# A change to a kernel

A Trainium2 kernel in raw Bass. Each change is traced through the code before it is run; then its result is given, and at the end why.

## The inputs

The reference program's inputs, by name, type and shape:

~~~text
L0_attn_x: float32 [4, 1024, 128]
L0_attn_qkv_w: float32 [384, 128]
L0_attn_proj_w: float32 [128, 128]
L0_attn_proj_b: float32 [128]
L0_attn_slopes: float32 [16]
L0_ffn_gate: float32 [8, 128]
L0_ffn_corr_bias: float32 [8]
L0_ffn_w1: float32 [8, 64, 64]
L0_ffn_w2: float32 [8, 64, 64]
L0_ffn_fc1_w: float32 [64, 128]
L0_ffn_fc2_w: float32 [128, 64]
L0_ffn_up_w: float32 [512, 128]
L0_ffn_down_w: float32 [128, 512]
~~~

## The kernel

This version passes the check below. Parts that the changes do not touch are left out, as marked.

~~~python
from contextlib import ExitStack
import numpy as np
import concourse.bass as bass
from concourse import mybir
F32 = mybir.dt.float32
F32R = mybir.dt.float32r
BF16 = mybir.dt.bfloat16
ALU = mybir.AluOpType
ACT = mybir.ActivationFunctionType
AX = mybir.AxisListType
P = 128
BATCH, SEQ, DIM = 4, 1024, 128
HEADS = 16
HD = DIM // HEADS
# ... lines 15 to 21 left out
CHUNK = 512
TILES = CHUNK // P
CHUNKS = BATCH * SEQ // CHUNK
HALVES = SEQ // CHUNK
GH = 4
HG = HEADS // GH
NGRP = BATCH * HG
KT = SEQ // P
PARTS = 3
# ... lines 31 to 33 left out
QK_ROWS = PARTS * PARTS * HD
SHIFT_ROW = QK_ROWS
PLAIN_K = SHIFT_ROW + PARTS
BIAS_ROW = 96
BIAS_ROWS = PARTS + KT * PARTS + PARTS
# ... lines 39 to 43 left out
UNITS = KT * GH
ROUTE_STEPS = 15
QKV_COL = P
ROT_COL = QKV_COL + 3 * DIM
IN_COL = ROT_COL + 2 * DIM
W_COLS = IN_COL + HIDDEN
class Chunk:
    def __init__(self, pair, k):
# ... lines 52 to 55 left out
        self.seen = self.batch + 1
        self.loads_ahead = not (isinstance(self.n, int) and self.n + 2 >= CHUNKS)
        self.at_least = self.n if isinstance(pair, int) else 2 + k
# ... lines 59 to 66 left out
        body(Chunk(pair, 1), False)
    body(Chunk(BATCH - 1, 0), False)
    body(Chunk(BATCH - 1, 1), True)
    tail(Chunk(BATCH - 1, 1))
def shape_constants():
    c = {}
    inv = (1.0 / np.float32(10000.0) ** (np.arange(0, HD, 2, dtype=np.float32) / np.float32(HD))).astype(np.float32)
    ang = (np.arange(SEQ, dtype=np.float32)[None, :] * inv[:, None]).astype(np.float32)
    rows = np.arange(P) % HD % HALF
    cos, sin = np.cos(ang.astype(np.float64))[rows], np.sin(ang.astype(np.float64))[rows]
    c["rope"] = np.stack([cos * SCALE, sin * SCALE, cos, sin], 1).astype(np.float32)
    pos = np.arange(SEQ)
    block, r = pos // P, pos % P
    part = np.arange(BIAS_ROWS) % PARTS
    kside, qside = np.zeros((BIAS_ROWS, SEQ)), np.zeros((BIAS_ROWS, SEQ))
    kside[:PARTS], qside[:PARTS] = r, 1.0
    for j in range(KT):
        at = PARTS * (1 + j)
        kside[at:at + PARTS] = P * (block - j)
        qside[at:at + PARTS] = block == j
    kside[-PARTS:], qside[-PARTS:] = 1.0, -r
    c["biasrows"] = np.stack([qside, kside], 1).astype(np.float32)
    sel = np.zeros((BIAS_ROWS, 2, 4), np.float32)
    for row in range(BIAS_ROWS):
        last = row >= BIAS_ROWS - PARTS
        sel[row, 0, 3 if last else part[row]] = 1.0
        sel[row, 1, part[row] if last else 3] = 1.0
    c["biassel"] = sel.reshape(BIAS_ROWS, 8)
    key, query = np.arange(P)[:, None], np.arange(P)[None, :]
    c["diag"] = np.stack([np.minimum(key - query, 0), np.minimum(query - key, 0)], 1).astype(np.float32)
    tri = np.tril(np.ones((EXPERTS, EXPERTS), np.float32), -1)
    c["earlier"] = np.broadcast_to(tri.reshape(1, -1), (P, EXPERTS * EXPERTS)).copy()
    c["ident"] = np.eye(P, dtype=np.float32)
    c["headsum"] = (np.arange(P)[:, None] // HD == np.arange(HEADS)[None, :]).astype(np.float32)
    return c
def program(nc, io, consts, out):
    ctx = ExitStack()
    with ctx:
        def sb(name, shape, dt=F32):
            return ctx.enter_context(nc.sbuf_tensor(name, shape, dt))
        def sem(name):
            return ctx.enter_context(nc.semaphore(name))
        x1_dram = nc.dram_tensor("x1_scratch", [BATCH * SEQ, DIM], F32)
        part_dram = [nc.dram_tensor(f"{n}_parts", [PARTS, BATCH * DIM, SEQ], BF16) for n in "qk"]
        shift_dram = nc.dram_tensor("shift_parts", [PARTS, BATCH * HEADS, SEQ], BF16)
        v_dram = nc.dram_tensor("v_scratch", [NGRP, P, KT, GH * VW], F32)
        o_dram = nc.dram_tensor("o_scratch", [BATCH * HEADS, VW, SEQ], F32)
        x_tiles = io["L0_attn_x"].rearrange("b (h t p) c -> (b h) p t c", p=P, t=TILES)
        x1_tiles = x1_dram[:, :].rearrange("(n t p) c -> n p t c", p=P, t=TILES)
        out_tiles = out.rearrange("b (h t p) c -> (b h) p t c", p=P, t=TILES)
        part_chunk = [d[:, :].rearrange("a (b c) (h t) -> b h c a t", b=BATCH, h=HALVES) for d in part_dram]
        part_group = [d[:, :].rearrange("a (g j d) t -> g a d j t", j=GH, d=HD) for d in part_dram]
        shift_group = shift_dram[:, :, :].rearrange("a (g j) t -> g a j t", j=GH)
        shift_heads = shift_dram[:, :, :].rearrange("a (b h) t -> a h b t", b=BATCH)
        shift_rows = shift_dram[:, :, :].rearrange("a (g j) (q r) -> g (j q) a r", j=GH, r=P)
        v_chunk = v_dram[:, :, :, :].rearrange("(b g) p (h k) c -> b h p g (k c)", b=BATCH, h=HALVES)
        v_group = v_dram[:, :, :, :]
        o_group = o_dram[:, :, :].rearrange("(g j) r t -> g j r t", j=GH)
        rden_dram = nc.dram_tensor("rden_scratch", [BATCH * HEADS, SEQ], F32)
        den_batch = o_dram[:, :, :].rearrange("(b j) r (e t) -> b j e r t", b=BATCH, t=P)[:, :, :, HD, :]
        rden_batch = rden_dram[:, :].rearrange("(b j) (e t) -> b j e t", b=BATCH, t=P)
        rden_chunk = rden_dram[:, :].rearrange("(b j) (h t) -> b h j t", b=BATCH, h=HALVES)
        o_chunk = o_dram[:, :, :].rearrange("(b j) r (h t) -> b h j r t", b=BATCH, h=HALVES)
        ident = sb("ident", [P, P])
        earlier = sb("earlier", [P, EXPERTS, EXPERTS])
        corr = sb("corr", [P, EXPERTS])
        proj_bias = sb("proj_bias", [P, DIM])
        w_hi = sb("w_hi", [P, W_COLS], F32R)
        w_lo = sb("w_lo", [P, W_COLS], F32R)
        w_out = sb("w_out", [P, HT, DIM])
        proj_t = sb("proj_t", [P, DIM])
        headsum = sb("headsum", [P, HEADS], BF16)
        norm_max = sb("norm_max", [HEADS, 2, CHUNKS])
        bound_ok = sb("bound_ok", [1, 1], mybir.dt.int32)
        head_scale = sb("head_scale", [P, BATCH * HEADS, 3])
        diag = sb("diag", [P, 2, P])
        bias_rows = sb("bias_rows", [P, 2, SEQ], BF16)
        bias_sel = sb("bias_sel", [P, 8])
        x_ln = sb("x_ln", [P, 2, TILES, DIM])
        rope = sb("rope", [P, 4, SEQ])
# ... lines 147 to 162 stand in the diff
            def tmp(name, shape, dt=F32):
                return own.enter_context(nc.sbuf_tensor(name, shape, dt))
            raw_up = tmp("raw_up", [P, ST, DIM])
            raw_w1 = tmp("raw_w1", [P, 4, LATENT])
            raw_w2 = tmp("raw_w2", [LATENT, EXPERTS, INTER])
            raw_fc1 = tmp("raw_fc1", [LATENT, DIM])
            raw_fc2 = tmp("raw_fc2", [P, LATENT])
            raw_down = tmp("raw_down", [P, SHARED])
            raw_gate = tmp("raw_gate", [EXPERTS, DIM])
            raw_qkv = tmp("raw_qkv", [P, 3, DIM])
            raw_proj = tmp("raw_proj", [P, DIM])
            w_all = tmp("w_all", [P, W_COLS])
            w1_t = tmp("w1_t", [LATENT, EXPERTS * INTER])
            fc2_t = tmp("fc2_t", [LATENT, DIM])
            headsum_f32 = tmp("headsum_f32", [P, HEADS])
            bias_f32 = tmp("bias_f32", [P, 2, SEQ])
            slope8 = tmp("slope8", [P, BATCH * HEADS])
            part_hi = tmp("part_hi", [P, BATCH * HEADS], BF16)
            part_mid = tmp("part_mid", [P, BATCH * HEADS], BF16)
            part_low = tmp("part_low", [P, BATCH * HEADS], BF16)
            rest1 = tmp("rest1", [P, BATCH * HEADS])
            rest2 = tmp("rest2", [P, BATCH * HEADS])
            bank = [own.enter_context(nc.psum_tensor(f"prep{i}", [P, CHUNK], F32)) for i in range(8)]
            prep_mm, prep_cp, prep_v = sem("prep_mm"), sem("prep_cp"), sem("prep_v")
            shared_in, w_whole, hi_ready = sem("shared_in"), sem("w_whole"), sem("hi_ready")
            known = IN_COL + SHARED
            gate_cols, qkv_cols, rot_cols = w_all[:, 0:P], w_all[:, QKV_COL:ROT_COL], w_all[:, ROT_COL:IN_COL]
            slopes = io["L0_attn_slopes"].rearrange("(a h) -> a h", a=1)
            br = slice(BIAS_ROW, FULL_K)
            fold_loads = [
                (ident[:, :], consts["ident"]),
                (raw_w1[:, :, :], io["L0_ffn_w1"].rearrange("(t e) i l -> (e i) t l", e=2)),
                (raw_w2[:, :, :], io["L0_ffn_w2"].rearrange("e l i -> l e i")),
                (raw_fc1[:, :], io["L0_ffn_fc1_w"]),
                (raw_fc2[:, :], io["L0_ffn_fc2_w"]),
            ]
            loads = [
                (raw_up[:, :, :], io["L0_ffn_up_w"].rearrange("(t p) c -> p t c", p=P)),
                (raw_down[:, :], io["L0_ffn_down_w"]),
                (raw_gate[:, :], io["L0_ffn_gate"]),
                (raw_qkv[:, :, :], io["L0_attn_qkv_w"].rearrange("(s p) c -> p s c", p=P)),
                (raw_proj[:, :], io["L0_attn_proj_w"]),
            ]
            table_loads = [
                (earlier[:, :, :], consts["earlier"].rearrange("p (a b) -> p a b", a=EXPERTS)),
                (corr[:, :], io["L0_ffn_corr_bias"].rearrange("(a h) -> a h", a=1).broadcast_to([P, EXPERTS])),
                (proj_bias[:, :], io["L0_attn_proj_b"].rearrange("(a h) -> a h", a=1).broadcast_to([P, DIM])),
                (slope8[:, :].rearrange("p (b h) -> p b h", b=BATCH), slopes.unsqueeze(1).broadcast_to([P, BATCH, HEADS])),
                (diag[:, :, :], consts["diag"]),
                (headsum_f32[:, :], consts["headsum"]),
                (bias_f32[br, :, :], consts["biasrows"]),
                (bias_sel[br, :], consts["biassel"]),
            ]
            @block.sync
            def _(sp):
                for dst, src in fold_loads:
                    sp.dma_start(dst, src).then_inc(f_loaded, 16)
                for dst, src in loads:
                    sp.dma_start(dst, src).then_inc(c_loaded, 16)
                for dst, src in table_loads:
                    sp.dma_start(dst, src).then_inc(t_loaded, 16)
                for n in range(2):
                    sp.dma_start(x_ln[:, n], x_tiles[n]).then_inc(ln_loaded[n], 16)
                sp.dma_start(rope[:, :, :], consts["rope"]).then_inc(rope_loaded, 16)
            @block.gpsimd
            def _(pool):
                for i in range(2):
                    nc.gpsimd.memset(q_op[i][64:BIAS_ROW], 0.0)
                    nc.gpsimd.memset(k_op[i][64:BIAS_ROW], 1.0)
                nc.gpsimd.memset(ones[:, :], 1.0)
            @block.scalar
            def _(act):
                act.wait_ge(prep_mm, 2)
                def copy(dst, src):
                    return nc.scalar.activation(dst, src, ACT.Copy)
                copy(w_all[:, IN_COL:known], bank[0][:, :]).then_inc(shared_in, 1)
                copy(w_out[:, 0:ST, :], bank[2][:, :].rearrange("p (t n) -> p t n", n=DIM))
                copy(proj_t[:, :], bank[7][:, 0:P])
                act.wait_ge(shared_in, 1)
                act.wait_ge(w_whole, 1)
# ... lines 243 to 269 left out
            def _(dve):
# ... lines 271 to 314 left out
                v.tensor_copy(w_out[:, ST:HT, :], bank[6][:, :].rearrange("p (t n) -> p t n", n=DIM))
# ... lines 316 to 321 left out
        token_pass(nc, sem, 1, locals())
        bound_shift(nc, sem, locals())
        exact_maxima(nc, sem, locals())
        attention(nc, sem, locals())
        token_pass(nc, sem, 2, locals())
def token_pass(nc, sem, number, env):
# ... lines 328 to 333 left out
    with ExitStack() as own:
        def sb(name, shape, dt=F32):
            return own.enter_context(nc.sbuf_tensor(f"p{number}_{name}", shape, dt))
        def ps(name, shape):
            return own.enter_context(nc.psum_tensor(f"p{number}_{name}", shape, F32))
        def s(name):
            return sem(f"p{number}_{name}")
        x = sb("x", [P, 2, TILES, DIM])
# ... lines 342 to 347 left out
        xn = sb("xn", [P, TILES, DIM])
        xn_t = sb("xn_t", [P, 2, 2, CHUNK], F32R)
        logit_t = sb("logit_t", [P, CHUNK])
# ... lines 351 to 367 left out
        relu = sb("relu", [P, HT, CHUNK])
        squared = sb("squared", [P, RT, CHUNK])
        hid = sb("hid", [P, HT, CHUNK])
        res = sb("res", [P, TILES, DIM])
        ps_t = ps("ps_t", [P, CHUNK])
        ps_g = ps("ps_g", [P, CHUNK])
        ps_h = ps("ps_h", [P, 2, CHUNK])
        ps_c = ps("ps_c", [P, CHUNK])
        ps_o = ps("ps_o", [P, TILES, DIM])
        ps_q = ps("ps_q", [P, 2, CHUNK])
# ... lines 378 to 388 left out
        if first:
            xn2 = sb("xn2", [P, TILES, DIM])
            xn2_t = sb("xn2_t", [P, 2, CHUNK], F32R)
            x_ln, ln_loaded, rope, rope_loaded = env["x_ln"], env["ln_loaded"], env["rope"], env["rope_loaded"]
            turn_a = sb("turn_a", [P, 2, CHUNK])
            turn_b = sb("turn_b", [P, 2, CHUNK])
            roped = sb("roped", [P, 2, CHUNK])
            left = sb("left", [P, 2, CHUNK])
            squares = sb("squares", [P, 2, CHUNK], BF16)
            parts = sb("parts", [P, 2, PARTS, CHUNK], BF16)
            v_ext = sb("v_ext", [P, HG, TILES, GH * VW])
# ... lines 400 to 406 left out
        else:
            x_in, o_in, rden, in_loaded = env["x_in"], env["o_in"], env["rden"], env["in_loaded"]
            x_biased = sb("x_biased", [P, TILES, DIM])
            o_norm = sb("o_norm", [P, CHUNK])
# ... lines 411 to 414 left out
        def _(sp):
            def load(c):
                if first:
                    sp.dma_start(x_ln[:, c.half], env["x_tiles"][c.n]).then_inc(ln_loaded[c.half], 16)
# ... lines 419 to 459 left out
        def _(pe):
# ... lines 461 to 528 left out
            def qkv(c):
                pe.wait_ge(xt2_ready, c.n + 1)
                for i, col in enumerate((QKV_COL, ROT_COL, QKV_COL + DIM, ROT_COL + DIM)):
# ... lines 532 to 537 left out
                for t in range(TILES):
                    col = QKV_COL + 2 * DIM
                    for i, (part, w) in enumerate(((0, w_hi), (1, w_hi), (0, w_lo))):
                        last = nc.tensor.matmul(ps_q[:, 0, t * P:(t + 1) * P], xn2_t[:, part, t * P:(t + 1) * P],
                                                w[:, col:col + DIM], start=(i == 0), stop=(i == 2))
                last.then_inc(v_made, 1)
            def norms(c):
# ... lines 545 to 547 left out
                for side in range(2):
                    last = nc.tensor.matmul(ps_q[0:HEADS, side, :], headsum[:, :], squares[:, side, :],
# ... lines 550 to 591 left out
        def _(act):
# ... lines 593 to 679 left out
            def tail(c):
                if first:
                    fill_bias_rows(on_scalar(nc), env, env["head_scale"], (env["q_op"][0], env["k_op"][0]))
# ... lines 683 to 742 left out
        def _(dve):
            v = nc.vector
            def moments(src, which, step, n):
# ... lines 746 to 758 left out
                v.tensor_scalar(var_in[:, which, :], var_n[:, which, :], 1.0 / DIM, EPS, ALU.mult,
# ... lines 760 to 768 left out
            def normalise_o(c):
                dve.wait_ge(in_loaded[c.half], 48 * c.seen)
# ... lines 771 to 773 left out
                v.tensor_tensor(o_norm[:, :], o_in[:, c.half, :], rden[:, c.half, :], ALU.mult).then_inc(o_ready, 1)
                v.tensor_tensor(x_biased[:, :, :], x_in[:, c.half],
                                proj_bias[:, :].unsqueeze(1).broadcast_to([P, TILES, DIM]),
                                ALU.add).then_inc(merged, 1)
            def merge(c):
# ... lines 779 to 782 left out
                v.tensor_tensor(x[:, c.half], x_biased[:, :, :], ps_q[:, 0, :].rearrange("p (t c) -> p t c", c=DIM),
# ... lines 784 to 796 left out
            def norm_source(c):
                return x_ln[:, c.half] if first else x[:, c.half]
            def norm_moments(c):
                if first:
                    dve.wait_ge(ln_loaded[c.half], 16 * c.seen)
# ... lines 802 to 877 left out
            def residual(c):
                dve.wait_ge(ffn_made, c.n + 1)
                if first:
                    dve.wait_ge(x_loaded[c.half], 16 * c.seen)
# ... lines 882 to 888 left out
            def rotary_products(c):
                at = slice(c.half * CHUNK, (c.half + 1) * CHUNK)
                for side in range(2):
                    if side == 1 and c.at_least >= 1:
                        dve.wait_ge(k_sum, c.n)
                    for i, dst in enumerate((turn_a, turn_b)):
                        dve.wait_ge(qk_made, 4 * c.n + 2 * side + i + 1)
                        v.tensor_tensor(dst[:, side, :], ps_q[:, i, :], rope[:, 2 * side + i, at],
# ... lines 897 to 913 left out
            def largest_norms(c):
                dve.wait_ge(norms_made, c.n + 1)
                v.tensor_reduce(env["norm_max"][:, :, bass.ds(c.n, 1)].rearrange("h s c -> h (s c)"), ps_q[0:HEADS, :, :],
# ... lines 917 to 942 left out
                for m in range(RT):
                    scale(c, m)
                    if first and c.at_least >= 1:
                        for t in ((0, 1), (2,), (3,), ())[m]:
                            norm2(c.next(-1), t)
                    if m == 1 and not end:
                        take_low(c.next())
                if first and c.loads_ahead:
                    norm_moments(c.next(2))
                if first and c.at_least >= 1:
                    take_low2(c.next(-1))
                    rotary_products(c.next(-1))
                if not first and c.loads_ahead:
                    normalise_o(c.next(2))
                if not end:
                    route(c.next())
                if first and c.loads_ahead:
                    norm_centre(c.next(2))
                if first and c.at_least >= 1:
                    rotary_q(c.next(-1))
                residual(c)
            def tail(c):
                if first:
                    largest_norms(c.next(-1))
                    for t in range(TILES):
                        norm2(c, t)
                    take_low2(c)
                    rotary_products(c)
                    rotary_q(c)
                    largest_norms(c)
            in_chunks(dve, lead, body, tail)
def load_merge(sp, env, c):
    half, loaded = c.half, env["in_loaded"][c.half]
    sp.dma_start(env["x_in"][:, half], env["x1_tiles"][c.n]).then_inc(loaded, 16)
    sp.dma_start(env["o_in"][:, half], env["o_chunk"][c.batch, half][:, 0:HD, :]).then_inc(loaded, 16)
    sp.dma_start(env["rden"][:, half], env["rden_chunk"][c.batch, half].unsqueeze(1)
                 .broadcast_to([HEADS, HD, CHUNK])).then_inc(loaded, 16)
def load_sums(sp, env, batch):
    sp.dma_start(env["den_all"][:, batch], env["den_batch"][batch]).then_inc(env["den_loaded"], 16)
def reciprocals(nc, dve, env, batch):
    dve.wait_ge(env["den_loaded"], 16 * max(batch + 1, BATCH - 1))
    nc.vector.reciprocal(env["den_rec"][:, batch], env["den_all"][:, batch]).then_inc(env["den_turned"], 1)
def store_reciprocals(sp, env, batch):
    sp.wait_ge(env["den_turned"], batch + 1)
    sp.dma_start(env["rden_batch"][batch], env["den_rec"][:, batch]).then_inc(env["den_stored"], 16)
def load_parts(sp, env, group, q_op, k_op, loaded):
    for a in range(PARTS):
        for b in range(PARTS):
            at = HD * (PARTS * a + b)
            sp.dma_start(q_op[at:at + HD], env["part_group"][0][group, b]).then_inc(loaded, 16)
            sp.dma_start(k_op[at:at + HD], env["part_group"][1][group, a]).then_inc(loaded, 16)
PART_LOADS = 2 * PARTS * PARTS
def on_vector(nc):
    return lambda out, in_, factor: nc.vector.tensor_scalar(out, in_, factor, None, ALU.mult)
def on_scalar(nc):
    return lambda out, in_, factor: nc.scalar.activation(out, in_, ACT.Copy, scale=factor)
def fill_bias_row(multiply, env, now, ops, n):
    br = slice(BIAS_ROW, FULL_K)
    j, side = divmod(n, 2)
    return multiply(ops[side][br, j, :], env["bias_rows"][br, side, :], now[br, j, 1 + side:2 + side])
def fill_bias_rows(multiply, env, now, ops):
    for n in range(2 * GH):
        last = fill_bias_row(multiply, env, now, ops, n)
    return last
def pieces(limit):
    cuts = sorted({0, CHUNK, SEQ, limit})
    return [(lo, hi, hi <= limit) for lo, hi in zip(cuts, cuts[1:])]
def bound_shift(nc, sem, env):
    norm_max, bound_ok, ident = env["norm_max"], env["bound_ok"], env["ident"]
    ones = env["ones"]
    with ExitStack() as own:
        def sb(name, shape, dt=F32):
            return own.enter_context(nc.sbuf_tensor(f"bs_{name}", shape, dt))
        product = sb("product", [HEADS, BATCH])
        both = sb("both", [HEADS, 2, BATCH])
        bound = sb("bound", [HEADS, BATCH])
        half = sb("half", [HEADS, BATCH])
        within = sb("within", [HEADS, BATCH])
        all_within = sb("all_within", [HEADS, 1])
        minus = sb("minus", [HEADS, BATCH])
# ... lines 1023 to 1029 stand in the diff
        rows = [(a, b) for a in range(PARTS) for b in range(BATCH)]
        def widen(multiply, a, b):
            return multiply(shift[:, a, b, :], ones[:, :], part[:, a, b:b + 1])
        block = own.enter_context(nc.Block())
        @block.gpsimd
        def _(pool):
            nc.gpsimd.memset(half[:, :], 0.5).then_inc(half_set, 1)
            pool.wait_ge(half_set, 1)
            pool.wait_ge(step, 2)
            nc.gpsimd.tensor_tensor(bound[:, :], product[:, :], half[:, :], ALU.pow).then_inc(rooted, 1)
        @block.tensor
        def _(pe):
            pe.wait_ge(judged, 1)
            nc.tensor.transpose(ps[0:1, 0:HEADS], all_within[:, :], ident[0:HEADS, 0:HEADS]).then_inc(turned, 1)
        @block.vector
        def _(dve):
            v = nc.vector
            v.tensor_reduce(both[:, :, :], norm_max[:, :, :].rearrange("h s (b c) -> h s b c", c=HALVES),
                            AX.X, ALU.max).then_inc(step, 1)
            dve.wait_ge(step, 1)
            v.tensor_tensor(product[:, :], both[:, 0, :], both[:, 1, :], ALU.mult).then_inc(step, 1)
            dve.wait_ge(rooted, 1)
            v.tensor_scalar(within[:, :], bound[:, :], SHIFT_LIMIT, None, ALU.is_le).then_inc(step, 1)
            dve.wait_ge(step, 3)
            v.tensor_reduce(all_within[:, :], within[:, :], AX.X, ALU.min).then_inc(judged, 1)
            v.tensor_scalar(minus[:, :], bound[:, :], -1.0, None, ALU.mult).then_inc(step, 1)
            dve.wait_ge(step, 4)
            v.tensor_copy(hi[:, :], minus[:, :]).then_inc(step, 1)
            dve.wait_ge(step, 5)
            v.tensor_copy(part[:, 0, :], hi[:, :])
            v.tensor_tensor(left[:, :], minus[:, :], hi[:, :], ALU.subtract).then_inc(step, 1)
            dve.wait_ge(step, 6)
            v.tensor_copy(mid[:, :], left[:, :]).then_inc(step, 1)
            dve.wait_ge(step, 7)
            v.tensor_copy(part[:, 1, :], mid[:, :])
            v.tensor_tensor(part[:, 2, :], left[:, :], mid[:, :], ALU.subtract).then_inc(step, 1)
            dve.wait_ge(step, 8)
            for a, b in rows[3:]:
                last = widen(on_vector(nc), a, b)
            last.then_inc(ready, 1)
            dve.wait_ge(turned, 1)
            v.tensor_reduce(bound_ok[:, :], ps[0:1, 0:HEADS], AX.X, ALU.min).then_inc(step, 1)
        @block.scalar
        def _(act):
            act.wait_ge(step, 8)
            for a, b in rows[:3]:
                last = widen(on_scalar(nc), a, b)
            last.then_inc(ready, 1)
        @block.sync
        def _(sp):
# ... lines 1080 to 1085 stand in the diff
    with ExitStack() as own:
        def sb(name, shape, dt=F32):
            return own.enter_context(nc.sbuf_tensor(f"mx_{name}", shape, dt))
        def s(name):
            return sem(f"mx_{name}")
        q_op, k_op = env["q_op"][1], env["k_op"][1]
        now = sb("now", [P, 2, GH, 3])
        largest = sb("largest", [P, UNITS])
        largest_t = sb("largest_t", [UNITS, P])
        rest = sb("rest", [UNITS, P])
        shift = sb("shift", [UNITS, PARTS, P], BF16)
        scores = own.enter_context(nc.psum_tensor("mx_scores", [P, 2, SEQ], F32))
        ps_t = own.enter_context(nc.psum_tensor("mx_ps_t", [P, CHUNK], F32))
# ... lines 1099 to 1104 stand in the diff
            with sp.If(sp.value_load(bound_ok[0:1, 0:1], min_val=0, max_val=1) == 0):
                sp.wait_ge(env["shift_stored"], 16 * PARTS)
                load_parts(sp, env, 0, q_op, k_op, loaded)
                with sp.Fori(0, NGRP - 1) as g:
                    sp.wait_ge(scores_made, UNITS * (g + 1))
                    load_parts(sp, env, g + 1, q_op, k_op, loaded)
                    sp.wait_ge(shift_ready, g + 1)
                    sp.dma_start(env["shift_rows"][g], shift[:, :, :]).then_inc(shift_stored, 16)
# ... lines 1113 to 1118 stand in the diff
                with pe.Fori(0, NGRP) as g:
                    pe.wait_ge(loaded, 16 * PART_LOADS * (g + 1))
                    pe.wait_ge(bias_set, g + 1)
                    for j in range(GH):
                        for qt in range(KT):
                            u = KT * j + qt
                            pe.wait_ge(reduced, UNITS * g + u + 1)
                            for lo, hi, behind in pieces(qt * P):
                                rows = FULL_K if behind else PLAIN_K
                                last = nc.tensor.matmul(scores[:, u % 2, lo:hi], q_op[0:rows, j, qt * P:(qt + 1) * P],
                                                        k_op[0:rows, j, lo:hi], start=True, stop=True)
                            last.then_inc(scores_made, 1)
                    pe.wait_ge(reduced, UNITS * (g + 1) + 2)
                    nc.tensor.transpose(ps_t[0:UNITS, 0:P], largest[:, :], ident[:, :]).then_inc(turned, 1)
        @block.vector
        def _(dve):
            with dve.If(dve.value_load(bound_ok[0:1, 0:1], min_val=0, max_val=1) == 0):
                v = nc.vector
                v.memset(largest[:, :], 0.0).then_inc(reduced, 2)
                def fill(g, par):
                    v.tensor_copy(now[:, par], head_scale[:, bass.ds(GH * g, GH), :]).then_inc(now_set, 1)
                    dve.wait_ge(now_set, g + 1)
                    fill_bias_rows(on_vector(nc), env, now[:, par], (q_op, k_op)).then_inc(bias_set, 1)
                def group(g, par, end):
                    for j in range(GH):
                        for qt in range(KT):
                            u = KT * j + qt
                            dve.wait_ge(scores_made, UNITS * g + u + 1)
                            block_at = scores[:, u % 2, qt * P:(qt + 1) * P]
                            v.scalar_tensor_tensor(out=block_at, in0=diag[:, 1, :],
                                                   scalar=now[:, par, j, 0:1], in1=block_at,
                                                   op0=ALU.mult, op1=ALU.add).then_inc(diag_added, 1)
                            dve.wait_ge(diag_added, UNITS * g + u + 1)
                            v.tensor_reduce(largest[:, u:u + 1], scores[:, u % 2, :], AX.X, ALU.max).then_inc(reduced, 1)
                    if not end:
                        fill(g + 1, 1 - par)
                    dve.wait_ge(turned, g + 1)
                    v.tensor_scalar(largest_t[:, :], ps_t[0:UNITS, 0:P], -1.0, None, ALU.mult).then_inc(part_step, 1)
                    dve.wait_ge(part_step, 4 * g + 1)
                    if not isinstance(g, int) or g >= 1:
                        dve.wait_ge(shift_stored, 16 * g)
                    v.tensor_copy(shift[:, 0, :], largest_t[:, :]).then_inc(part_step, 1)
                    dve.wait_ge(part_step, 4 * g + 2)
                    v.tensor_tensor(rest[:, :], largest_t[:, :], shift[:, 0, :], ALU.subtract).then_inc(part_step, 1)
                    dve.wait_ge(part_step, 4 * g + 3)
                    v.tensor_copy(shift[:, 1, :], rest[:, :]).then_inc(part_step, 1)
                    dve.wait_ge(part_step, 4 * g + 4)
                    v.tensor_tensor(shift[:, 2, :], rest[:, :], shift[:, 1, :], ALU.subtract).then_inc(shift_ready, 1)
                fill(0, 0)
                group(0, 0, False)
                with dve.Fori(0, NGRP // 2 - 1) as pair:
                    group(2 * pair + 1, 1, False)
                    group(2 * pair + 2, 0, False)
                group(NGRP - 1, 1, True)
def attention(nc, sem, env):
    diag, head_scale = env["diag"], env["head_scale"]
    with ExitStack() as own:
        def sb(name, shape, dt=F32):
            return own.enter_context(nc.sbuf_tensor(f"at_{name}", shape, dt))
        def s(name):
            return sem(f"at_{name}")
        q_op, k_op = env["q_op"], env["k_op"]
        now = sb("now", [P, 2, GH, 3])
        v_op = [sb(f"v_op{i}", [P, KT, GH * VW]) for i in range(2)]
        weights = sb("weights", [P, PSTEPS, GH, SEQ])
        o_out = sb("o_out", [P, SEQ])
        start = sb("start", [1, 3])
        scores = own.enter_context(nc.psum_tensor("at_scores", [P, SLOTS, SEQ], F32))
        acc = own.enter_context(nc.psum_tensor("at_acc", [P, SEQ], F32))
        qk_loaded, v_loaded = env["qk_loaded"], [s("v_loaded0"), s("v_loaded1")]
        now_set, bias_set = s("now_set"), s("bias_set")
        scores_made, diag_added = s("scores_made"), s("diag_added")
        slots_free = s("slots_free")
        steps_free = s("steps_free")
        o_ready, o_stored = s("o_ready"), s("o_stored")
        block = own.enter_context(nc.Block())
        def in_groups(eng, body):
            body(0, 0, 0, False)
            with eng.Fori(0, NGRP // 2 - 1) as pair:
                body(2 * pair + 1, 1, pair, False)
                body(2 * pair + 2, 0, pair + 1, False)
# ... lines 1200 to 1219 stand in the diff
                for par in range(2):
                    g = 2 * pair + par
                    sp.wait_ge(scores_made, UNITS * (g + 1))
                    load(g + 2, par)
                    sp.wait_ge(steps_free, KT * (g + 1) + PSTEPS)
                    load_v(g + 2, par)
                    store(g)
            for b in range(BATCH - 1):
                load_sums(sp, env, b)
            store(NGRP - 2)
            for b in range(BATCH - 1):
                store_reciprocals(sp, env, b)
            sp.wait_ge(env["den_stored"], 16 * (BATCH - 1))
            load_merge(sp, env, Chunk(0, 0))
            load_merge(sp, env, Chunk(0, 1))
            store(NGRP - 1)
            sp.wait_ge(o_stored, 16 * GH * NGRP + 1)
        @block.gpsimd
        def _(pool):
            nc.gpsimd.memset(start[:, 0:1], 0.0).then_inc(slots_free, SLOTS)
            nc.gpsimd.memset(start[:, 1:2], 0.0).then_inc(steps_free, PSTEPS)
            nc.gpsimd.memset(start[:, 2:3], 0.0).then_inc(o_stored, 1)
        @block.tensor
        def _(pe):
# ... lines 1244 to 1250 stand in the diff
                pe.wait_ge(slots_free, UNITS * g + before)
                for lo, hi, ahead in pieces((kt + 1) * P):
                    rows = PLAIN_K if ahead else FULL_K
                    last = nc.tensor.matmul(scores[:, u % SLOTS, lo:hi], k_op[par][0:rows, j, kt * P:(kt + 1) * P],
                                            q_op[par][0:rows, j, lo:hi], start=True, stop=True)
                last.then_inc(scores_made, 1)
            def weigh(g, par, seen, kt, half):
                if half == 0:
                    pe.wait_ge(slots_free, SLOTS + UNITS * g + GH * (kt + 1))
                    if kt == 0:
                        pe.wait_ge(v_loaded[par], 16 * (seen + 1))
                if kt == 0:
                    pe.wait_ge(o_ready, 2 * g + 1 + half)
                cols = slice(half * CHUNK, (half + 1) * CHUNK)
                for j in range(GH):
                    last = nc.tensor.matmul(acc[32 * j:32 * j + VW, cols], v_op[par][:, kt, VW * j:VW * (j + 1)],
                                            weights[:, kt % PSTEPS, j, cols], start=(kt == 0), stop=(kt == KT - 1))
                if half == 1:
                    last.then_inc(steps_free, 1)
            def body(g, par, seen, end):
                def ahead(kt, j):
                    if kt < KT:
                        score(g, par, seen, GH * kt + j)
                    elif not end:
                        score(g + 1, 1 - par, seen + par, GH * (kt - KT) + j)
                for kt in range(KT):
                    ahead(kt + 1, 2)
                    weigh(g, par, seen, kt, 0)
                    ahead(kt + 1, 3)
                    ahead(kt + 2, 0)
                    weigh(g, par, seen, kt, 1)
                    ahead(kt + 2, 1)
            for u in range(GH + 2):
                score(0, 0, 0, u)
            in_groups(pe, body)
        @block.vector
        def _(dve):
            v = nc.vector
            def take_scales(g, par):
                v.tensor_copy(now[:, par], head_scale[:, bass.ds(GH * g, GH), :]).then_inc(now_set, 1)
            def read_acc(g, half):
                if half == 0:
                    dve.wait_ge(steps_free, KT * (g + 1) + PSTEPS)
                    dve.wait_ge(o_stored, 16 * GH * g + 1)
                cols = slice(half * CHUNK, (half + 1) * CHUNK)
                v.tensor_copy(o_out[:, cols], acc[:, cols]).then_inc(o_ready, 1)
            def body(g, par, seen, end):
                for u in range(UNITS):
                    kt, j = divmod(u, GH)
                    if u in (GH + 1, GH + 2) and (not isinstance(g, int) or g > 0):
                        read_acc(g - 1, u - GH - 1)
                    dve.wait_ge(scores_made, UNITS * g + u + 1)
                    block_at = scores[:, u % SLOTS, kt * P:(kt + 1) * P]
                    v.scalar_tensor_tensor(out=block_at, in0=diag[:, 0, :], scalar=now[:, par, j, 0:1],
                                           in1=block_at, op0=ALU.mult, op1=ALU.add).then_inc(diag_added, 1)
                    if u == FILL_FROM - 1 and not end:
                        take_scales(g + 1, 1 - par)
                    if end and u % FILL_FROM == FILL_FROM - 1 and u // FILL_FROM < BATCH - 1:
                        reciprocals(nc, dve, env, u // FILL_FROM)
                    n = (u - FILL_FROM) // 2
                    if u >= FILL_FROM and u % 2 == 0 and n < 2 * GH and not end:
                        if n == 0:
                            dve.wait_ge(now_set, g + 2)
                        row = fill_bias_row(on_vector(nc), env, now[:, 1 - par], (q_op[1 - par], k_op[1 - par]), n)
                        if n == 2 * GH - 1:
                            row.then_inc(bias_set, 1)
            v.memset(acc[:, :], 0.0).then_inc(o_ready, 2)
            take_scales(0, 0)
            dve.wait_ge(now_set, 1)
            in_groups(dve, body)
            read_acc(NGRP - 1, 0)
            read_acc(NGRP - 1, 1)
        @block.scalar
        def _(act):
            with act.Fori(0, NGRP) as g:
                for u in range(UNITS):
                    kt, j = divmod(u, GH)
                    if j == 0:
                        act.wait_ge(steps_free, KT * g + kt + 1)
                    act.wait_ge(diag_added, UNITS * g + u + 1)
# ... lines 1331 to 1335 left out
def kernel(**inputs):
# ... lines 1337 to 1347 left out
    out = nc.dram_tensor("out_0_dram", (BATCH, SEQ, DIM), F32, kind="ExternalOutput").ap()
# ... lines 1349 to 1351 left out
~~~

## The check

Each version is built for the chip and then run in the instruction-level simulator with its race detector on. The run must end, and the outputs must be finite and agree with the reference within bounds. A version can fail by a data race, a semaphore race, a deadlock, NaN or inf, wrong values, a read of memory that it has not written, or a refusal by the build. The simulator fills memory that was never written with NaN and refuses most reads of bytes that still belong to an earlier tile.

## Change 1, to the kernel above

~~~diff
--- before.py
+++ after.py
@@ -147,16 +147,15 @@
         q_op = [sb(f"q_op{i}", [P, GH, SEQ], BF16) for i in range(2)]
         k_op = [sb(f"k_op{i}", [P, GH, SEQ], BF16) for i in range(2)]
         ones = sb("ones", [HEADS, SEQ], BF16)
-        x_in = sb("x_in", [P, 2, TILES, DIM])
-        o_in = sb("o_in", [P, 2, CHUNK])
-        rden = sb("rden", [P, 2, CHUNK])
-        den_all = sb("den_all", [P, BATCH, P])
-        den_rec = sb("den_rec", [P, BATCH, P])
+        bound_rows = sb("bound_rows", [HEADS, PARTS, BATCH, SEQ], BF16)
+        x_in = x_ln
+        o_in, rden = (rope[:, i, :].rearrange("p (h t) -> p h t", h=HALVES) for i in range(2))
+        den_all, den_rec = (rope[:, 2 + i, 0:BATCH * P].rearrange("p (b t) -> p b t", b=BATCH) for i in range(2))
         ln_loaded, rope_loaded = [sem("ln_loaded0"), sem("ln_loaded1")], sem("rope_loaded")
         qk_loaded = [sem("qk_loaded0"), sem("qk_loaded1")]
         in_loaded = [sem("in_loaded0"), sem("in_loaded1")]
         den_loaded, den_turned, den_stored = sem("den_loaded"), sem("den_turned"), sem("den_stored")
-        shift_stored = sem("shift_stored")
+        shift_stored, first_shift = sem("shift_stored"), sem("first_shift")
         w_ready = sem("w_ready")
         f_loaded, c_loaded, t_loaded = sem("f_loaded"), sem("c_loaded"), sem("t_loaded")
         with nc.Block() as block, ExitStack() as own:
@@ -1023,7 +1022,7 @@
         left = sb("left", [HEADS, BATCH])
         hi, mid = sb("hi", [HEADS, BATCH], BF16), sb("mid", [HEADS, BATCH], BF16)
         part = sb("part", [HEADS, PARTS, BATCH])
-        shift = sb("shift", [HEADS, PARTS, BATCH, SEQ], BF16)
+        shift = env["bound_rows"]
         ps = own.enter_context(nc.psum_tensor("bs_ps", [P, CHUNK], F32))
         step, rooted, turned = sem("bs_step"), sem("bs_rooted"), sem("bs_turned")
         half_set, ready, judged = sem("bs_half_set"), sem("bs_ready"), sem("bs_judged")
@@ -1080,6 +1079,9 @@
             load_parts(sp, env, 0, env["q_op"][0], env["k_op"][0], env["qk_loaded"][0])
             sp.wait_ge(ready, 2)
             for a in range(PARTS):
+                row = env["q_op"][0][SHIFT_ROW + a:SHIFT_ROW + a + 1]
+                sp.dma_start(row, shift[0:GH, a, 0, :]).then_inc(env["first_shift"], 16)
+            for a in range(PARTS):
                 sp.dma_start(env["shift_heads"][a], shift[:, a]).then_inc(env["shift_stored"], 16)
 def exact_maxima(nc, sem, env):
     ident, diag, head_scale, bound_ok = env["ident"], env["diag"], env["head_scale"], env["bound_ok"]
@@ -1099,6 +1101,7 @@
         loaded, now_set, bias_set = s("loaded"), s("now_set"), s("bias_set")
         scores_made, diag_added, reduced = s("scores_made"), s("diag_added"), s("reduced")
         turned, part_step, shift_ready, shift_stored = s("turned"), s("part_step"), s("shift_ready"), s("shift_stored")
+        replaced = s("replaced")
         block = own.enter_context(nc.Block())
         @block.sync
         def _(sp):
@@ -1113,6 +1116,9 @@
                 sp.wait_ge(shift_ready, NGRP)
                 sp.dma_start(env["shift_rows"][NGRP - 1], shift[:, :, :]).then_inc(shift_stored, 16)
                 sp.wait_ge(shift_stored, 16 * NGRP)
+                sp.wait_ge(env["first_shift"], 16 * PARTS)
+                sp.dma_start(env["q_op"][0][SHIFT_ROW:PLAIN_K], env["shift_group"][0]).then_inc(replaced, 16)
+                sp.wait_ge(replaced, 16)
         @block.tensor
         def _(pe):
             with pe.If(pe.value_load(bound_ok[0:1, 0:1], min_val=0, max_val=1) == 0):
@@ -1200,20 +1206,17 @@
             body(NGRP - 1, 1, NGRP // 2 - 1, True)
         @block.sync
         def _(sp):
-            def load_shift(g, par):
-                sp.dma_start(q_op[par][SHIFT_ROW:PLAIN_K], env["shift_group"][g]).then_inc(qk_loaded[par], 16)
             def load(g, par):
                 load_parts(sp, env, g, q_op[par], k_op[par], qk_loaded[par])
-                load_shift(g, par)
+                sp.dma_start(q_op[par][SHIFT_ROW:PLAIN_K], env["shift_group"][g]).then_inc(qk_loaded[par], 16)
             def load_v(g, par):
                 sp.dma_start(v_op[par][:, :, :], env["v_group"][g]).then_inc(v_loaded[par], 16)
             def store(g):
                 sp.wait_ge(o_ready, 2 * g + 4)
                 for j in range(GH):
                     sp.dma_start(env["o_group"][g, j], o_out[32 * j:32 * j + VW, :]).then_inc(o_stored, 16)
+            load_v(0, 0)
             sp.wait_ge(env["shift_stored"], 16 * PARTS)
-            load_shift(0, 0)
-            load_v(0, 0)
             load(1, 1)
             load_v(1, 1)
             with sp.Fori(0, NGRP // 2 - 1) as pair:
@@ -1244,7 +1247,11 @@
             def score(g, par, seen, u):
                 kt, j = divmod(u, GH)
                 if u == 0:
-                    pe.wait_ge(qk_loaded[par], 16 * (PART_LOADS + 1) * (seen + 1))
+                    if isinstance(g, int) and g == 0:
+                        pe.wait_ge(qk_loaded[0], 16 * PART_LOADS)
+                        pe.wait_ge(env["first_shift"], 16 * PARTS)
+                    else:
+                        pe.wait_ge(qk_loaded[par], 16 * ((PART_LOADS + 1) * (seen + 1) - (1 - par)))
                     if not (isinstance(g, int) and g == 0):
                         pe.wait_ge(bias_set, g)
                 before = {0: 2, 1: 3, 2: 1}.get(u, u + 1)
~~~

### Trace

1. Hunks in order.
- Hunk 1: `x_in`, `o_in`, `rden`, `den_all` and `den_rec` become views of `x_ln` and `rope`. A persistent `bound_rows` [16,3,4,1024] BF16 and the semaphore `first_shift` are added.
- Hunk 2: the `shift` of `bound_shift` is now `bound_rows`.
- Hunk 3: three DMAs copy `shift[0:GH, a, 0, :]` into rows 72+a of `q_op[0]`, each incrementing `first_shift` by 16.
- Hunks 4 and 5: the exact path gains a DMA of `shift_group[0]` into rows 72:75 of `q_op[0]`, on the new semaphore `replaced`.
- Hunk 6: `load_shift(0, 0)` goes, and `load_v(0, 0)` moves above the `shift_stored` wait.
- Hunk 7: the u == 0 wait of `score` gets new thresholds.

2. View shapes and names. `x_ln` and `rope` are created by the `sb` lines above the views, so both names exist. `rope[:, i, :]` has 1024 columns and becomes [P,2,512] for i = 0, 1, which are the old shapes of `o_in` and `rden`. `rope[:, 2 + i, 0:512]` becomes [P,4,128], the old `den_all` and `den_rec`. The four views lie in four different rope rows, so `load_sums` into row 2, `reciprocals` into row 3 and `load_merge` into rows 0 and 1 never share bytes. `env["o_in"][:, half]` indexes an AP instead of a tensor; the kernel already indexes rearranged APs, as in `env["shift_heads"][a]`.

3. Does anything still need `x_ln` or `rope` when the views are written? The earliest writes are `load_sums` and `load_merge` in the attention block. Printed readers of the old contents are `norm_source` (`x_ln[:, c.half] if first`), `norm_moments` (under `if first`) and `rotary_products`, called only when `first`. All run in pass 1, two blocks earlier. Pass 2 unpacks `x_in, o_in, rden` only, and its norm source is `x`. The x_ln loads are counted by `dve.wait_ge(ln_loaded[c.half], 16 * c.seen)`, and pass 1 reads every chunk, so none is still in flight. The elided rope wait is not shown; pass 1 needs the table in any case.

4. Space. The views remove 4096·3 + 2048·2 = 16384 B, and `bound_rows` adds 3·4·1024·2 = 24576 B, so 8192 B net per partition outside `bound_shift`. With SHARED 512, HT 8 and EXPERTS 8 inferred from the printed bank copies and loads, the persistent total is about 106148 B: w_hi/w_lo 14336, operands 32768, rope 16384, bound_rows 24576, bias_rows 4096, x_ln 4096, w_out 4096, and about 5.9 KB of the rest. Usable space is about 208 KiB = 212992 B by the Trainium skill's SBUF page, leaving about 106.8 KB.
- Pass 1's printed tensors come to about 92.4 KB (relu and hid 16384 each, squared 8192, xn_t 8192, the `first` set about 33 KB). About 14 KB stays for the elided statistics and routing tensors. That total cannot be closed.
- Attention: `kt % PSTEPS` with a static slot per group asks that PSTEPS divide 8. PSTEPS 8 would need 128 KiB, too much for the old version also, so at most 4: 64 KiB plus about 6.5 KB. It fits.

5. First-shift contents. `shift[h, a, b, :]` has the head on the partition. Group 0 of `shift_group` is `(g j)` = rows 0..3 of (batch, head), that is batch 0, heads 0..3. The new DMA takes partitions 0..3, part a, batch 0, and writes partition 72+a as [1,4,1024] in order j, t. That equals `shift_group[0]` element for element, 4096 on both sides. The shapes are [1,4,1024] against [4,1024]. Is a differing shape legal? `store_reciprocals` already copies [128,128] onto [16,8,128], and `rden` takes [16,8,512] into [128,512]. Partitions on both sides come from dim 0 alone, as the skill's DMA rules want.

6. Order of the first-shift DMAs. They come after `sp.wait_ge(ready, 2)`, one increment from each widening engine. `load_parts` writes rows 0 to 71 (9·8 = 72), so rows 72..74 are disjoint from the in-flight part loads. The memset of rows 64:96 belongs to the preparation block. `fill_bias_rows` touches rows from 96 up. No overlap.

7. Lifetime of the source. The stores are not waited for inside `bound_shift`. The source is now persistent and nothing writes it again, so later allocations cannot land on bytes being read. That also bears on moving `load_v(0, 0)` up: `v_op[0]` can no longer cover a block whose DMA read is still going. The DRAM source `v_dram` is written in pass 1. The removed ordering for it was only the `shift_stored` wait, which never counted v stores, so the move takes away no v dependency. Where pass 1 waits for its stores is elided.

8. Exact path, bound_ok == 0. SP waits `shift_stored` (local) to 16·16, so `shift_rows[0]` has landed in DRAM. It then waits `first_shift` ≥ 48, so all three earlier writes have landed, and only then rewrites rows 72:75. The write-after-write is ordered by completion counts, the order the DMA page demands. `wait_ge(replaced, 16)` finishes it before the block ends. Does the maxima matmul read these rows? It uses `q_op[1]`, whose rows 72..74 are still the memset zeros. The attention loads for group 1 come later, as before.

9. Counts of `qk_loaded`. PART_LOADS = 18.
- Group 0: 18 loads, 288; the wait is 16·18 = 288.
- Group 2 (par 0, seen 1): 288 + 304 = 592; the wait is 16·(38 − 1) = 592.
- Group 14 (seen 7): 288 + 7·304 = 2416; the wait is 16·(152 − 1) = 2416.
- Group 1: 304 = 16·19; group 15 (seen 7): 2432 = 16·152.

`score(g + 1, 1 - par, seen + par, ...)` yields seen 0 for group 1, pair+1 for 2·pair+2, then pair+1 for 2·pair+3, matching these. Can group 2's increments meet group 0's wait? Its loads follow `scores_made` ≥ 32, which needs the PE past that wait.

10. `first_shift` in attention. The PE waits 48 before its first score, and on the short path nothing else writes those rows before it. Group 2's reload of rows 72:75 is behind `scores_made` ≥ 32, hence behind that wait. Both waiters want the full total of 48, which no partial set reaches. The `bias_set` wait keeps its guard.

11. Deadlock. SP in attention still waits on `shift_stored` = 48, issued in `bound_shift` unconditionally. The PE's new wait has three unconditional producers. `replaced` has its producer right ahead of it on SP. No cycle forms.

12. Weighing. No certain or possible ordering fault was found. The riskiest new access is the exact path's rewrite of rows 72:75 against the early copies, closed by `sp.wait_ge(env["first_shift"], 16 * PARTS)` and `sp.wait_ge(replaced, 16)`. The open remainder is pass 1's space, with roughly 14 KB for unseen small tensors. The forecast is that the version passes.

Verdict before the run: it passes the check (chance of passing: 87 in 100).

### Result

The version passed the check.

## Why change 1 passed

A near version failed with a data race:

~~~text
RaceCondition: Single-core race (core 0)
WRITE(at_weights) without proper synchronization with prior op READ(bs_shift) that updates shift_stored to 16, but this WRITE only waited on shift_stored >= 0. The prior op is SDMA packets on HWDGE queue of SP (qSPDynamicHW) engines 0,1,2,3,4,5,6,7,8,9,10,11,12,13,14,15 (#112 on engine 0).
Prior Instruction I-3030 :  SP DMACopy out=[dt.bfloat16@shift_parts_set:[[1024, 16], [16384, 4], [1, 1024]]] in=[dt.bfloat16@bs_shift_set:[[12288, 16], [1024, 4], [1, 1024]]] queue=qSPDynamicHW mode=Copy oob_is_err=True cce_op=AluOpType.bypass single_packet=False ant_dge_precooked=True  update:S[shift_stored]+=16
[cut]
~~~

From that version to this one:

~~~diff
--- before.py
+++ after.py
@@ -148,9 +148,8 @@
         k_op = [sb(f"k_op{i}", [P, GH, SEQ], BF16) for i in range(2)]
         ones = sb("ones", [HEADS, SEQ], BF16)
-        x_in = sb("x_in", [P, 2, TILES, DIM])
-        o_in = sb("o_in", [P, 2, CHUNK])
-        rden = sb("rden", [P, 2, CHUNK])
-        den_all = sb("den_all", [P, BATCH, P])
-        den_rec = sb("den_rec", [P, BATCH, P])
+        bound_rows = sb("bound_rows", [HEADS, PARTS, BATCH, SEQ], BF16)
+        x_in = x_ln
+        o_in, rden = (rope[:, i, :].rearrange("p (h t) -> p h t", h=HALVES) for i in range(2))
+        den_all, den_rec = (rope[:, 2 + i, 0:BATCH * P].rearrange("p (b t) -> p b t", b=BATCH) for i in range(2))
         ln_loaded, rope_loaded = [sem("ln_loaded0"), sem("ln_loaded1")], sem("rope_loaded")
         qk_loaded = [sem("qk_loaded0"), sem("qk_loaded1")]
@@ -1024,5 +1023,5 @@
         hi, mid = sb("hi", [HEADS, BATCH], BF16), sb("mid", [HEADS, BATCH], BF16)
         part = sb("part", [HEADS, PARTS, BATCH])
-        shift = sb("shift", [HEADS, PARTS, BATCH, SEQ], BF16)
+        shift = env["bound_rows"]
         ps = own.enter_context(nc.psum_tensor("bs_ps", [P, CHUNK], F32))
         step, rooted, turned = sem("bs_step"), sem("bs_rooted"), sem("bs_turned")
@@ -1217,7 +1216,6 @@
                 for j in range(GH):
                     sp.dma_start(env["o_group"][g, j], o_out[32 * j:32 * j + VW, :]).then_inc(o_stored, 16)
-            sp.wait_ge(env["first_shift"], 16 * PARTS)
+            load_v(0, 0)
             sp.wait_ge(env["shift_stored"], 16 * PARTS)
-            load_v(0, 0)
             load(1, 1)
             load_v(1, 1)
~~~

The easiest break is the life of the shift buffer. The three `shift_heads` stores read it, and `bound_shift` ends with no wait for them. Before the change it was scoped, but SP waited for `shift_stored` at 48 and only then issued `load_shift(0, 0)`. The PE's group 0 wait of 16·19 = 304 on `qk_loaded[0]` needed that load, and the chain through `scores_made` and `diag_added` carried the order to ACT.

The change removes that load. The PE now waits for 288 and for `first_shift` at 48, and neither shows that the stores have finished. What keeps it right is `shift = env["bound_rows"]`, with `bound_rows` allocated for the whole program: no later tensor gets those bytes and nothing rewrites them.

The near version kept the scoped `shift = sb("shift", ...)`. Its message names READ(bs_shift) by I-3030 and a WRITE(at_weights) that waited only on `shift_stored >= 0`. I-3030 raises the semaphore to 16, so it is the first of the three stores. The writer is likely ACT's exp into `weights`; that line is left out. In the near version SP's own wait for `shift_stored` ordered what SP issued after it, such as `load_v(0, 0)`, and through `v_loaded` the PE's weighing, but not the first write of `weights`. The message gives the rule: a reuse of bytes must be ordered after the DMA that reads them. The DMA page agrees that only the full count shows a DMA finished. The effect on a chip was not run.

The trace in hindsight. The forecast was right. Step 7 decided it: the source is "now persistent and nothing writes it again, so later allocations cannot land on bytes being read". It tied this to `v_op[0]`; the near run shows `at_weights` as the tensor at risk, and no step followed the order that the removed `load_shift(0, 0)` had given ACT. Step 12 named a different riskiest access, the rewrite of rows 72:75.

Step 3 is false in "two blocks earlier": pass 1 is three blocks before attention, with `bound_shift` and `exact_maxima` between; the conclusion stands.

Step 4 worked with SHARED, HT, EXPERTS, VW and PSTEPS without seeing their definitions. Its totals recount correctly, but "about 5.9 KB of the rest" is slightly off: the remaining persistent tensors come to 5796 B, about 5.8 KB, which is what the total of 106148 B contains. The pass settles the open space doubt. Whether the run entered the exact path is not printed, so step 8 stays a code argument.

To carry over. When a change removes a load or wait, trace which other engines got their order from it, and check that every scoped buffer still being read by a DMA is either waited for by the next writer of its bytes or kept allocated.
